# Stacked transformer with global attention, windowed rotary attention and gated feed-forward layers

A Trainium2 kernel in raw Bass, and a series of changes to it. Each change is traced through the code, then its result is given.

After a first stage of full attention over all batches, `layers` walks every later layer as a pipeline of turns, four per batch of 512 tokens, where turn `t` works on tiles `t` to `t + 4` at different stages. The sync engine loads token tiles into `xs` and windows into `xw` from the DRAM buffer `xd`, and `store_tokens` writes finished batches back there for the next layer. The tensor engine transposes, projects into `pool3` and `pool1`, forms scores and sums values. The scalar engine copies, squares and exponentiates, while the vector engine and the pool engine rotate, normalise and add to the residual `x`. Only semaphores order the engines; most are counted once per tile, so turn `t` waits for a count such as `t + 4`.

## The inputs

The reference program's inputs, by name, type and shape:

~~~text
L0_attn_x: float32 [8, 512, 128]
L0_attn_w_qkv: float32 [128, 3072]
L0_attn_w_out: float32 [1024, 128]
L0_attn_b_out: float32 [128]
L0_attn_logit_scale: float32 [16, 1, 1]
L0_ffn_Wqkv: float32 [6, 128, 3072]
L0_ffn_q_scale: float32 [6, 64]
L0_ffn_k_scale: float32 [6, 64]
L0_ffn_Wo: float32 [6, 1024, 128]
L0_ffn_ln_g: float32 [6, 128]
L0_ffn_ln_b: float32 [6, 128]
L0_ffn_W1: float32 [6, 128, 682]
L0_ffn_b1: float32 [6, 682]
L0_ffn_W2: float32 [6, 341, 128]
L0_ffn_b2: float32 [6, 128]
~~~

## The kernel

This version passes the check below. Parts that the changes do not touch are left out, as marked.

~~~python
from contextlib import ExitStack
import numpy as np
import concourse.bass as bass
from concourse import mybir
P = 128
ALU = mybir.AluOpType
ACT = mybir.ActivationFunctionType
F32 = mybir.dt.float32
I32 = mybir.dt.int32
BF16 = mybir.dt.bfloat16
X = mybir.AxisListType.X
DIM = 128
H, DH = 16, 64
PAIRS = H // 2
INNER = H * DH
WIN = 32
KEYS = 2 * WIN
CST = 3 * 128 + KEYS
SEQ = 512
NU = SEQ // P
NW = P // WIN
QK_SCALE = 8.0
MAX_LOG_SCALE = float(np.log(1.0 / 0.01))
NORM_FLOOR = 1e-24
EPS = 1e-5
FH = int(DIM * 4 * 2 / 3)
CH = [P, P, FH - 2 * P]
NC = len(CH)
ONES_ROW = 96
NEG = -1e30
RS = 11
RS_POOL = 12
STEPS = PAIRS * NU
NB_ = 8
FOLD = {(0, 3): 0, (1, 0): 1, (1, 2): 2, (1, 3): 3}
class Turn:
    def __init__(self, l, b, c, v, first=False, last=False):
        self.l, self.b, self.c, self.v, self.first, self.last = l, b, c, v, first, last
        self.static = isinstance(b, int)
        self.t = l * (NB_ * NU) + b * NU + c
        self.f1, self.f2 = l * NB_ + b - 1, l * NB_ + b - 2
        self.ahead = v if not self.static or b < NB_ - 1 else 1 - v
    def has(self, k):
        if not self.static:
            return True
        n = self.b * NU + self.c + k
        return (not self.first or n >= 0) and (not self.last or n < NB_ * NU)
    def ffn(self, d):
        if not self.static:
            return True
        return (not self.first or self.b >= d) and (not self.last or self.b - d < NB_)
    def first_batch(self):
        return self.static and self.b == 0
    def finishes(self):
        return self.last and not (self.static and self.b < 2)
    def turn_of(self, b, c):
        return self.static and self.b == b and self.c == c
    def batch(self, d):
        return (self.b + d) % NB_ if self.static else self.b + d
def build(nc, x_in, consts, a_logit, a_bout, a_wqk, a_wv, a_wo, l_wqk, l_wv, l_wo, l_scale, l_w1, l_w2, l_small, out, xd, accd):
    NB = x_in.shape[0]
    L = l_w1.shape[0]
    NBLK = NB * NU
# ... lines 64 to 66 left out
    with ExitStack() as ctx:
        def sb(name, shape, dt=F32):
            return ctx.enter_context(nc.sbuf_tensor(name, shape, dt))
        credits = {}
        def sem(name, credit=0):
            s = ctx.enter_context(nc.semaphore(name))
            credits[name] = (s, credit)
            return s
        def at(name, n):
            return n + credits[name][1]
# ... lines 77 to 152 left out
        ps = ctx.enter_context(nc.psum_tensor("ps", [P, 8 * 512], F32))
        def bank(n, w=1):
            return ps[:, 512 * n:512 * (n + w)]
# ... lines 156 to 272 left out
        def keys(odd, u):
            rows = slice(odd * DH, (odd + 1) * DH)
            return (kpad[rows].rearrange("p (a s) c -> p a s c", s=2)[:, :, odd, WIN + u * P:WIN + (u + 1) * P],
                    pool2[rows].rearrange("p (h c) -> p h c", h=PAIRS))
        def layers(eng, turn):
            def layer(l, v, first=False, last=False):
                for b in range(-1 if first else 0, 2):
                    for c in range(NU):
                        turn(Turn(l, b, c, v, first, last))
                with eng.Fori(2, NB - 1) as b:
                    for c in range(NU):
                        turn(Turn(l, b, c, v, first, last))
                for b in range(NB - 1, NB + 2 if last else NB):
                    for c in range(NU):
                        turn(Turn(l, b, c, v, first, last))
            layer(0, 0, first=True)
            with eng.Fori(0, L // 2 - 1) as pair:
                layer(pair * 2 + 1, 1)
                layer(pair * 2 + 2, 0)
            layer(L - 1, 1, last=True)
        def periods(b, first, last):
            for a in range(-2 if first else 0, PAIRS + 3 if last else PAIRS):
                yield a, b * PAIRS + a, lambda d, a=a: (not first or a + d >= 0) and (not last or a + d < PAIRS)
        def all_batches(eng, attend):
            attend(0, True, False)
            with eng.Fori(1, NB - 1) as b:
                attend(b, False, False)
            attend(NB - 1, False, True)
        def past(eng, s, n):
            if not (isinstance(n, int) and n <= 0):
                eng.wait_ge(s, n)
        def fold_part(s):
            if s.static and s.b == -1:
                return 0, 0, s.c
            if s.static and not s.last and (s.b, s.c) in FOLD:
                return s.l + 1, 1 - s.v, FOLD[s.b, s.c]
            return None
        def slot(h):
            return h % 2 * PAIRS + h // 2
        def heads(ap, n):
            return ap.rearrange("p (h d) -> p h d", h=n)
        def newton(pool, done, count, root, half, tmp, steps=range(RS_POOL)):
            const = c15[:, 0:root.shape[-1]]
            for step in steps:
                to, a, b, op = ((tmp, root, root, ALU.mult), (tmp, tmp, half, ALU.mult),
                                (tmp, const, tmp, ALU.subtract), (root, root, tmp, ALU.mult))[step % 4]
                if step:
                    pool.wait_ge(done, count * RS_POOL + step)
                nc.gpsimd.tensor_tensor(to, a, b, op).then_inc(done, 1)
        def rsqrt(src, dst, tmp, calls, pre, const):
            steps = [0]
            def link(ins):
                steps[0] += 1
                ins.then_inc(s_rs, 1)
                if steps[0] < RS:
                    nc.vector.wait_ge(s_rs, calls * RS + steps[0])
# ... lines 329 to 337 left out
        def _(sp):
# ... lines 339 to 348 left out
            def layer_row(ap, l):
                return ap[bass.ds(l, 1)].rearrange("a p n -> (a p) n")
            def layer_projection(l, v):
                sp.dma_start(wqkL[v], layer_row(l_wqk, l)).then_inc(s_wq, 16)
            def layer_value_output(l):
                sp.dma_start(wv[:].rearrange("p h d -> p (h d)"), layer_row(l_wv, l)).then_inc(s_wvo, 16)
                sp.dma_start(wo[:].rearrange("p h d -> p (h d)"), layer_row(l_wo, l)).then_inc(s_wvo, 16)
            def layer_scales(l):
                sp.dma_start(qks[:].rearrange("p a d -> p (a d)"),
                             l_scale[bass.ds(l, 1)].rearrange("a n -> (a n)").partition_broadcast(P)).then_inc(s_wqs, 16)
            def layer_up(l):
                sp.dma_start(w1[:], layer_row(l_w1, l)).then_inc(s_w1, 16)
                sp.dma_start(sm[:], layer_row(l_small, l)).then_inc(s_w1, 16)
            def layer_down(l):
                sp.dma_start(w2[:].rearrange("p c d -> p (c d)"), layer_row(l_w2, l)).then_inc(s_w2, 16)
            def store_tokens(b):
                rows = x[:, bass.ds(b * SEQ, SEQ)].rearrange("p (k d) -> p k d", k=NU)
                to = xd[bass.ds(b, 1)].rearrange("a n d -> (a n) d")
                sp.dma_start(to[WIN:WIN + SEQ, 0:DH].rearrange("(k p) d -> p k d", p=P), rows[:, :, 0:DH]).then_inc(s_xd, 16)
                sp.dma_start(to[WIN + 1:WIN + SEQ + 1, DH:DIM].rearrange("(k p) d -> p k d", p=P),
                             rows[:, :, DH:DIM]).then_inc(s_xd, 16)
            sp.dma_start(wqkL[0], a_wqk).then_inc(s_wa, 16)
            sp.dma_start(wv[:].rearrange("p h d -> p (h d)"), a_wv).then_inc(s_wa, 16)
            sp.dma_start(wo[:].rearrange("p h d -> p (h d)"), a_wo).then_inc(s_wa, 16)
            layer_up(0)
            layer_down(0)
            layer_scales(0)
            sp.wait_ge(s_zero, 1)
            for b in range(NB):
                sp.dma_start(xd[b, 0:WIN], zero[:]).then_inc(s_xd, 16)
                sp.dma_start(xd[b, WIN:WIN + 1, DH:DIM], zero[0:1, DH:DIM]).then_inc(s_xd, 16)
            def store_sums(b):
                sp.wait_ge(a_acc, (b + 1) * PAIRS)
                sp.dma_start(accd[:, b * SEQ:(b + 1) * SEQ], acc[:, b * SEQ:(b + 1) * SEQ]).then_inc(s_accd, 16)
            for b in range(NB):
                if b >= 2:
                    store_sums(b - 2)
                sp.wait_ge(a_xcp, at("a_xcp", b + 1))
                store_tokens(b)
            sp.wait_ge(a_p, 2 * NB * PAIRS)
            layer_projection(0, 0)
            store_sums(NB - 2)
            sp.wait_ge(s_xd, 64 * NB)
            sp.wait_ge(f_zero, 1)
            def turn(s):
                c, t = s.c, s.t
                if s.turn_of(-1, 2):
                    store_sums(NB - 1)
                    layer_value_output(0)
                    sp.wait_ge(s_accd, 16 * NB)
                if s.has(4):
                    past(sp, l_y, t)
                    if s.first and s.turn_of(0, 0):
                        sp.wait_ge(l_xt, NU)
                    rows = xd[bass.ds(s.batch(1), 1)].rearrange("a n d -> (a n) d")
                    sp.dma_start(xs[:, c], rows[WIN + c * P:WIN + (c + 1) * P]).then_inc(l_xs[c], 16)
                if c == 2 and s.ffn(2) and not s.finishes():
                    sp.wait_ge(s_xd, 32 * (2 * NB + s.f2 + 1))
                if s.has(3):
                    u = (c + 3) % NU
                    rows = xd[bass.ds(s.batch(c > 0), 1)].rearrange("a n d -> (a n) d")
                    for twice in range(2):
                        for old in range(2):
                            lo = twice * KEYS + (1 - old) * WIN
                            key0 = u * P + (1 - old) * WIN
                            sp.dma_start(xw[lo:lo + WIN, u],
                                         rows[key0:key0 + P].rearrange("(w k) d -> k w d", w=NW)).then_inc(l_xw[u], 16)
                if s.turn_of(0, 0) and not s.last:
                    sp.wait_ge(s_m, (s.l + 1) * NU)
                    layer_value_output(s.l + 1)
                if s.turn_of(0, 3) and not s.last:
                    past(sp, l_pk, s.l * NBLK)
                    layer_projection(s.l + 1, 1 - s.v)
                    sp.wait_ge(s_tab, s.l + 1)
                    layer_scales(s.l + 1)
                if s.turn_of(1, 2) and not s.first:
                    sp.wait_ge(f_o, s.l * NB)
                    layer_down(s.l)
                if s.turn_of(1, 2) and s.last:
                    sp.wait_ge(l_o, s.l * NBLK)
                    sp.dma_start(wm[:], accd[:]).then_inc(s_accr, 16)
                if s.turn_of(NB - 1, 0) and not s.last:
                    sp.wait_ge(f_bs, s.l + 1)
                    layer_up(s.l + 1)
                if c == 1 and s.ffn(2):
                    if s.finishes():
                        b = s.batch(-2)
                        sp.wait_ge(s_fin, b + 1)
                        sp.dma_start(out_dram[bass.ds(b, 1)].rearrange("b p k d -> p (b k) d"),
                                     x[:, bass.ds(b * SEQ, SEQ)].rearrange("p (k d) -> p k d", k=NU)).then_inc(s_out, 16)
                    else:
                        sp.wait_ge(f_x, s.f2 + 1)
                        store_tokens(s.batch(-2))
                if c == 3 and s.has(0):
                    b = s.batch(0)
                    rows = x[:, bass.ds(b * SEQ, SEQ)].rearrange("p (k d) -> p k d", k=NU)
                    sp.wait_ge(l_x, t + 1)
                    sp.dma_start(xsh[:, :, 0:DH], rows[:, :, 0:DH]).then_inc(f_ld, 16)
                    sp.dma_start(xsh[1:P, :, DH:DIM], rows[0:P - 1, :, DH:DIM]).then_inc(f_ld, 16)
                    sp.dma_start(xsh[0:1, 1:NU, DH:DIM], rows[P - 1:P, 0:NU - 1, DH:DIM]).then_inc(f_ld, 16)
# ... lines 449 to 451 left out
        def _(pool):
# ... lines 453 to 455 left out
            def copy_batch(b):
                pool.wait_ge(a_xn, b + 1)
                nc.gpsimd.tensor_copy(x[:, bass.ds(b * SEQ, SEQ)], xnn).then_inc(a_xcp, 1)
            def attend(b, first, last):
                for a, i, has in periods(b, first, last):
                    for j in range(NU):
                        if has(1) and j < 3:
# ... lines 463 to 466 left out
                        if has(0 if j else -1):
                            t, v = i * NU + j - 1, (j - 1) % NU
                            pool.wait_ge(a_rd, t + 1)
                            nc.gpsimd.tensor_tensor(eA[:, v], eA[:, v], ardn[:, v].unsqueeze(2).to_broadcast([P, 2, SEQ]),
                                                    ALU.mult).then_inc(a_pn, 1)
                        if a == 5 and j == 0 and not last:
                            copy_batch(b + 1)
            copy_batch(0)
# ... lines 475 to 477 left out
            def turn(s):
                c, t = s.c, s.t
                if s.has(1):
                    pool.wait_ge(l_rd, t + 2)
                    past(pool, l_pt, t + 1)
                    nc.gpsimd.tensor_tensor(heads(pn[:], H), heads(es[:], H),
                                            rden[:].unsqueeze(2).to_broadcast([P, H, KEYS]), ALU.mult).then_inc(l_p, 1)
                if s.has(3):
                    pool.wait_ge(l_rq, t + 4)
                    nc.gpsimd.tensor_tensor(t1[:, 0:INNER], t1[:, 0:INNER], t2[:, 0:INNER], ALU.add).then_inc(l_rotq, 1)
                    pool.wait_ge(l_rk, t + 4)
                    nc.gpsimd.tensor_tensor(t1[:, INNER:2 * INNER], t1[:, INNER:2 * INNER], t2[:, INNER:2 * INNER],
                                            ALU.add).then_inc(l_rotk, 1)
                    pool.wait_ge(l_gs, t + 4)
                    newton(pool, l_rs, t + 3, rn[:], ss[:], rt[:])
                if c == 0 and s.ffn(1):
                    n = s.f1
                    pool.wait_ge(f_gs, n + 1)
                    newton(pool, f_rs, n, frn[:], fhalf[:], frt[:])
                    past(pool, f_xt, n)
                    nc.gpsimd.tensor_tensor(heads(fnt, NU), xsh[:], agg[:, :, 0:1].to_broadcast([P, NU, DIM]),
                                            ALU.subtract).then_inc(f_dv, 1)
                    pool.wait_ge(f_dv, n + 1)
                    pool.wait_ge(f_rs, (n + 1) * RS_POOL)
                    nc.gpsimd.tensor_tensor(heads(fnt, NU), heads(fnt, NU), frn[:].unsqueeze(2).to_broadcast([P, NU, DIM]),
                                            ALU.mult).then_inc(f_xn, 1)
            layers(pool, turn)
        @block.scalar
        def _(act):
# ... lines 507 to 513 left out
            def copy_tokens(b):
                act.wait_ge(a_xt, b + 1)
                act.activation(xnT[:], ps_a, ACT.Copy).then_inc(a_xtsb, 1)
            def attend(b, first, last):
                for a, i, has in periods(b, first, last):
                    for j in range(NU):
                        if a == 6 and j == 0 and not last:
                            copy_tokens(b + 1)
                        if j == 1 and has(1):
# ... lines 523 to 542 left out
                        if j == 1 and has(2):
                            n = i + 2
                            act.wait_ge(a_qk, n * 2 + 1)
                            past(act, a_ss, n)
                            act.activation(sqA[:, 0:SEQ], qkA[:, a % 2, 0:2].rearrange("p u c -> p (u c)"),
                                           ACT.Square).then_inc(a_sq, 1)
                        if j == 2 and has(2):
                            n = i + 2
                            act.wait_ge(a_p, n * 2 + 2)
                            act.activation(qkA[:, a % 2, 2:4].rearrange("p u c -> p (u c)"), ps_a, ACT.Copy).then_inc(a_qk, 1)
                            act.wait_ge(a_qk, n * 2 + 2)
                            act.activation(sqA[:, SEQ:2 * SEQ], qkA[:, a % 2, 2:4].rearrange("p u c -> p (u c)"),
                                           ACT.Square).then_inc(a_sq, 1)
                        if has(0):
                            t = i * NU + j
                            act.wait_ge(a_nm, t + 1)
                            past(act, a_pt1, t - 3)
                            for h in range(2):
                                e = act.activation(eA[:, j, h], bank(j % 2 * 2 + h), ACT.Exp, bias=anm[:, j, h:h + 1],
                                                   scale=srn[:, a % 2, j, h:h + 1], accum_out=aden[:, j, h:h + 1])
                            e.then_inc(a_e, 1)
            copy_tokens(0)
            all_batches(act, attend)
            def copy_y(odd, src):
                return act.activation(y[:].rearrange("p (a s) (w q) -> p s w a q", s=2, w=NW)[:, odd],
                                      src.rearrange("p (w a q) -> p w a q", w=NW, a=PAIRS), ACT.Copy)
            def gelu(n, c, layer):
                if c == 0:
                    act.wait_ge(f_bs, layer)
                act.wait_ge(f_u, n * NC + (c + 1))
                past(act, f_h, n * NC + c)
                act.activation(fg[0:CH[c], :], bank(7)[0:CH[c], :], ACT.Gelu,
                               bias=b1s[0:CH[c], NC + c:NC + c + 1]).then_inc(f_g, 1)
            def turn(s):
                c, t = s.c, s.t
                if s.has(2):
                    act.wait_ge(l_tq, t + 3)
                    past(act, l_s, t + 2)
                    act.activation(qT[:].rearrange("p h c -> p (h c)"), pool0, ACT.Copy).then_inc(l_qT, 1)
                if s.has(3):
                    act.wait_ge(l_pq, t + 4)
                    past(act, l_ss, t + 3)
                    act.activation(sq[:, 0:INNER], pool3, ACT.Square).then_inc(l_sqq, 1)
                    act.wait_ge(l_pk, t + 4)
                    act.activation(sq[:, INNER:2 * INNER], pool1, ACT.Square).then_inc(l_sqk, 1)
                if s.has(2):
                    act.wait_ge(l_tk, t + 3)
                    act.activation(*keys(0, (c + 2) % NU), ACT.Copy)
                    act.activation(*keys(1, (c + 2) % NU), ACT.Copy).then_inc(l_kT, 1)
                part = fold_part(s)
                if part is not None:
                    n, v, q = part
                    act.wait_ge(s_m, n * NU + q + 1)
                    act.activation(mhL[v][:, q * 4:(q + 1) * 4].rearrange("p h d -> p (h d)"), ps_x, ACT.Copy).then_inc(s_msb, 1)
                if c == 0 and s.ffn(2):
                    gelu(s.f2, 2, None)
                if c == 1 and s.ffn(1):
                    act.wait_ge(f_xt, s.f1 + 1)
                    act.activation(fxn, bank(6), ACT.Copy).then_inc(f_T, 1)
                if c >= 2 and s.ffn(1):
                    gelu(s.f1, c - 2, s.l + (0 if s.first_batch() else 1))
                if s.has(1):
                    act.wait_ge(l_pt, t + 2)
                    past(act, l_y, t + 1)
                    act.activation(pT[:].rearrange("p h c -> p (h c)"), pool2, ACT.Copy).then_inc(l_pT, 1)
                if s.has(4):
                    act.wait_ge(l_xt, t + 5)
                    past(act, l_pk, t + 3)
                    act.activation(xT[:, c % 2], ps_x[:, 0:P], ACT.Copy).then_inc(l_xT, 1)
                if s.has(1):
                    act.wait_ge(l_y, t + 2)
                    past(act, l_o, t + 1)
                    copy_y(0, pool2).then_inc(l_y0sb, 1)
                    copy_y(1, pool0).then_inc(l_y1sb, 1)
                if s.has(2):
                    act.wait_ge(l_sub, t + 3)
                    act.activation(es[:], es[:], ACT.Exp, scale=QK_SCALE).then_inc(l_e, 1)
            act.wait_ge(s_zero, 2)
            layers(act, turn)
        @block.vector
        def _(dve):
            dve.wait_ge(s_ld, 16 * (4 + NB))
            nc.vector.tensor_scalar(sc[:], sc[:], MAX_LOG_SCALE, None, ALU.min).then_inc(s_sc, 1)
            nc.vector.memset(xsh[0:1, 0, DH:DIM], 0.0).then_inc(f_zero, 1)
            nc.vector.memset(fh[DH:P, NC - 1], 0.0).then_inc(s_row, 1)
            dve.wait_ge(s_row, 1)
            nc.vector.memset(fh[ONES_ROW:ONES_ROW + 1, NC - 1], 1.0).then_inc(s_row, 1)
            dve.wait_ge(s_sc, 2)
            with dve.Fori(0, NB) as b:
                for u in range(NU):
                    if u == 0:
                        dve.wait_ge(a_mvc, at("a_mvc", b))
                    stat = nc.vector.bn_stats(st[:, u], acc[:, bass.ds(b * SEQ + u * P, P)])
                stat.then_inc(a_st, 1)
                dve.wait_ge(a_st, b + 1)
                nc.vector.memset(rt[:, 0:NU], 0.0)
                for u in range(NU):
                    stat = nc.vector.bn_aggr(agg[:, u], st[:, u])
                stat.then_inc(a_mv, 1)
                dve.wait_ge(a_mv, at("a_mv", b + 1))
                nc.vector.tensor_copy(mv[:, bass.ds(b * NU, NU)], agg[:]).then_inc(a_mvc, 1)
            dve.wait_ge(a_mvc, at("a_mvc", NB))
            rsqrt((mv[:, :, 1], av[:]), rstd[:], artmp[:], 0, ALU.add, EPS)
            dve.wait_ge(s_rs, RS)
            def normalize_tokens(b):
                tokens = acc[:, bass.ds(b * SEQ, SEQ)]
                dve.wait_ge(a_xcp, at("a_xcp", b))
                past(dve, a_xt, b)
                nc.vector.tensor_tensor(heads(xnn, NU), heads(tokens, NU),
                                        mv[:, bass.ds(b * NU, NU), 0:1].to_broadcast([P, NU, DIM]), ALU.subtract).then_inc(a_dev, 1)
                dve.wait_ge(a_dev, b + 1)
# ... lines 654 to 656 left out
                nc.vector.tensor_tensor(heads(tokens, NU), heads(tokens, NU), boutb[:].unsqueeze(1).to_broadcast([P, NU, DIM]),
                                        ALU.add).then_inc(a_b, 1)
            def attend(b, first, last):
                for a, i, has in periods(b, first, last):
                    for j in range(NU):
                        if j == 0 and has(-3):
# ... lines 663 to 710 left out
                        if j == 3 and has(2):
# ... lines 712 to 717 left out
                            nc.vector.tensor_scalar(arn[:].bitcast(I32), ass[:].bitcast(I32), -0.5,
                                                    float(0x5F3759DF - (1 << 22)), ALU.mult, ALU.add).then_inc(a_gs, 1)
                        if a == 4 and j == 1 and not last:
                            normalize_tokens(b + 1)
            normalize_tokens(0)
# ... lines 723 to 734 left out
            def rotate(i, u, src, done):
                half = slice(i * INNER, (i + 1) * INNER)
                q3, t13, t23 = heads(src, H), heads(t1[:, half], H), heads(t2[:, half], H)
                nc.vector.tensor_tensor(t13, q3, tabl[:, 0, u, i].unsqueeze(1).to_broadcast([P, H, DH]), ALU.mult)
                for lo, hi in ((0, DH // 2), (DH // 2, 0)):
                    sine = nc.vector.tensor_tensor(
                        t23[:, :, lo:lo + DH // 2], q3[:, :, hi:hi + DH // 2],
                        tabl[:, 1, u, i, lo:lo + DH // 2].unsqueeze(1).to_broadcast([P, H, DH // 2]), ALU.mult)
                sine.then_inc(done, 1)
# ... lines 744 to 758 left out
            def gate(n, c):
                dve.wait_ge(f_g, n * NC + (c + 1))
                if c == 0:
                    past(dve, f_o, n)
                nc.vector.scalar_tensor_tensor(out=fh[0:CH[c], c], in0=bank(6)[0:CH[c], :], scalar=b1s[0:CH[c], c:c + 1],
                                               in1=fg[0:CH[c], :], op0=ALU.add, op1=ALU.mult).then_inc(f_h, 1)
# ... lines 765 to 776 left out
            def turn(s):
                c, t = s.c, s.t
                if s.has(1):
                    dve.wait_ge(l_e, t + 2)
                    nc.vector.tensor_reduce(den[:], heads(es[:], H), X, ALU.add).then_inc(l_den, 1)
                    dve.wait_ge(l_den, t + 2)
                    nc.vector.reciprocal(rden[:], den[:]).then_inc(l_rd, 1)
                if s.turn_of(NB - 1, 1) and not s.last:
                    scale_tables(s.l + 1)
                if s.has(3):
                    u = (c + 3) % NU
                    dve.wait_ge(l_sqq, t + 4)
                    past(dve, l_qn, t + 3)
                    rotate(0, u, pool3, l_rq)
                    dve.wait_ge(l_sqk, t + 4)
                    rotate(1, u, pool1, l_rk)
                    nc.vector.tensor_reduce(ss[:], heads(sq[:], 2 * H), X, ALU.add).then_inc(l_ss, 1)
                    dve.wait_ge(l_ss, t + 4)
                    nc.vector.tensor_scalar(ss[:], ss[:], NORM_FLOOR, 0.5, ALU.max, ALU.mult).then_inc(l_fl, 1)
                    dve.wait_ge(l_fl, t + 4)
                    nc.vector.tensor_scalar(rn[:].bitcast(I32), ss[:].bitcast(I32), -0.5, float(0x5F3759DF - (1 << 22)),
                                            ALU.mult, ALU.add).then_inc(l_gs, 1)
                if c == 0 and s.ffn(1):
                    statistics(s.f1)
                if s.has(0):
                    dve.wait_ge(l_o, t + 1)
                    xb = x[:, bass.ds((s.b * NU + c) * DIM, DIM)]
                    nc.vector.tensor_tensor(xb, xb, ps_o, ALU.add).then_inc(l_x, 1)
                if c == 0 and s.ffn(2):
                    gate(s.f2, 2)
                if c == 1 and s.ffn(2):
                    n = s.f2
                    dve.wait_ge(f_o, n + 1)
                    xb = x[:, bass.ds(s.batch(-2) * SEQ, SEQ)]
                    nc.vector.tensor_tensor(xb, xb, bank(7), ALU.add).then_inc(f_x, 1)
                    if s.finishes():
                        dve.wait_ge(f_x, n + 1)
                        dve.wait_ge(s_accr, 16)
                        nc.vector.tensor_tensor(xb, xb, wm[:, bass.ds(s.batch(-2) * SEQ, SEQ)], ALU.add).then_inc(s_fin, 1)
                if s.turn_of(1, 1):
                    ffn_bias(s.l)
                if c >= 2 and s.ffn(1):
                    gate(s.f1, c - 2)
                if s.has(2):
                    dve.wait_ge(l_s, t + 3)
                    nc.vector.tensor_reduce(mx[:], heads(pool1, H), X, ALU.max).then_inc(l_mx, 1)
                    dve.wait_ge(l_mx, t + 3)
                    past(dve, l_p, t + 2)
                    nc.vector.tensor_tensor(heads(es[:], H), heads(pool1, H),
                                            mx[:].unsqueeze(2).to_broadcast([P, H, KEYS]), ALU.subtract).then_inc(l_sub, 1)
                if s.has(3):
                    dve.wait_ge(l_rs, (t + 4) * RS_POOL)
                    dve.wait_ge(l_rotq, t + 4)
                    dve.wait_ge(l_rotk, t + 4)
                    past(dve, l_tk, t + 3)
                    nc.vector.tensor_tensor(heads(qn[:], 2 * H), heads(t1, 2 * H),
                                            rn[:].unsqueeze(2).to_broadcast([P, 2 * H, DH]), ALU.mult).then_inc(l_qn, 1)
# ... lines 834 to 836 left out
        def _(pe):
            def fold(n, q):
                pe.wait_ge(s_wvo, (n + 1) * 32)
                for h in range(H):
                    to = slot(h)
                    if to // 4 == q:
                        rows = slice(h % 2 * DH, (h % 2 + 1) * DH)
                        m = nc.tensor.matmul(ps_x[:, to % 4 * DIM:(to % 4 + 1) * DIM], wv[rows, h // 2], wo[rows, h // 2],
                                             start=True, stop=True)
                m.then_inc(s_m, 1)
            def project(src, i, v, pool):
                for s in range(2):
                    m = nc.tensor.matmul(pool[:, s * 512:(s + 1) * 512], src,
                                         wqkL[v][:, i * INNER + s * 512:i * INNER + (s + 1) * 512], start=True, stop=True)
                return m
            def transposes(i, pool, src):
                for a in range(PAIRS):
                    t = nc.tensor.transpose(pool[:, a * P:(a + 1) * P], src[:, i * INNER + a * P:i * INNER + (a + 1) * P], ident)
                return t
            pe.wait_ge(s_ld, 16 * (4 + NB))
# ... lines 857 to 860 left out
            def transpose_tokens(b):
                pe.wait_ge(a_xn, b + 1)
                for u in range(NU):
                    t = nc.tensor.transpose(ps_a[:, u * P:(u + 1) * P], xnn[:, u * P:(u + 1) * P], ident)
                t.then_inc(a_xt, 1)
            def attend(b, first, last):
                for a, i, has in periods(b, first, last):
                    for j in range(NU):
                        if has(0):
# ... lines 870 to 878 left out
                            m.then_inc(a_s, 1)
                        if a == 6 and j == 0 and not last:
                            pe.wait_ge(a_kT, i + 1)
                            pe.wait_ge(a_vsb, i + 2)
# ... lines 883 to 904 left out
                        if j == 0 and has(1):
                            n = i + 1
                            pe.wait_ge(a_qk, (n + 1) * 2)
                            if has(0):
                                pe.wait_ge(a_kT, n)
                            if a == 6 and not last:
                                pe.wait_ge(a_xtsb, b + 2)
                            for u in range(NU):
# ... lines 913 to 937 left out
                        if j < 2 and has(2):
                            n, c = i + 2, (a + 2) % PAIRS
                            if j == 0:
                                if (a + 2) % PAIRS == 0:
                                    pe.wait_ge(a_xtsb, b + (1 if first and a < 0 else 2))
                                past(pe, a_acc, i - 2)
                                past(pe, a_vsb, n)
# ... lines 945 to 964 left out
            def windows_times(u, pools):
                for w in range(NW):
                    for odd in range(2):
                        rows = slice(odd * KEYS, (odd + 1) * KEYS)
                        m = nc.tensor.matmul(pools[odd][:, w * PAIRS * WIN:(w + 1) * PAIRS * WIN], xw[rows, u, w],
                                             pT[rows, :, w * WIN:(w + 1) * WIN], start=True, stop=True)
                return m
            def ffn_transpose(n):
                pe.wait_ge(f_xn, n + 1)
                past(pe, f_h, n * NC)
                for k in range(NU):
                    t = nc.tensor.transpose(bank(6)[:, k * P:(k + 1) * P], fnt[:, k * P:(k + 1) * P], ident)
                t.then_inc(f_xt, 1)
            def ffn_up(n, c):
                pe.wait_ge(f_T, n + 1)
                past(pe, f_x, n)
                past(pe, f_h, n * NC + c)
                for half in range(2):
                    m = nc.tensor.matmul(bank(6 + half)[0:CH[c], :],
                                         w1s[:, half * FH + c * P:half * FH + c * P + CH[c]], fxn, start=True, stop=True)
                m.then_inc(f_u, 1)
            def ffn_down(n):
                pe.wait_ge(f_h, (n + 1) * NC)
                for k in range(NU):
                    for c in range(NC):
                        rows = P if c < NC - 1 else ONES_ROW + 1
                        m = nc.tensor.matmul(bank(7)[:, k * DIM:(k + 1) * DIM], fh[0:rows, c, k * P:(k + 1) * P],
                                             w2[0:rows, c], start=(c == 0), stop=(c == NC - 1))
                m.then_inc(f_o, 1)
            def ffn_bias(l):
                pe.wait_ge(s_w1, (l + 1) * 32)
                for half in range(2):
                    for c in range(NC):
                        col = half * NC + c
                        m = nc.tensor.matmul(ps_x[0:CH[c], col:col + 1],
                                             w1[:, half * FH + c * P:half * FH + c * P + CH[c]], sm[:, 1:2], start=True, stop=True)
                m.then_inc(f_b, 1)
            def turn(s):
                c, t = s.c, s.t
                part = fold_part(s)
                if s.has(2):
                    pe.wait_ge(l_qn, t + 3)
                    past(pe, l_y1sb, t + 1)
                    if s.has(3):
                        past(pe, l_xT, t + 4)
                    transposes(0, pool0, qn[:]).then_inc(l_tq, 1)
                    past(pe, l_y0sb, t + 1)
                    transposes(1, pool2, qn[:]).then_inc(l_tk, 1)
                if s.has(0):
                    pe.wait_ge(l_y0sb, t + 1)
                    pe.wait_ge(l_y1sb, t + 1)
                    if s.has(2):
                        pe.wait_ge(l_qT, t + 3)
                    if s.turn_of(0, 0):
                        pe.wait_ge(s_msb, (s.l + 1) * NU)
                    for odd in range(2):
                        for h in range(odd, H, 2):
                            m = nc.tensor.matmul(ps_o, y[:, h], mhL[s.v][:, slot(h)], start=(h == 0), stop=(h == H - 1))
                    m.then_inc(l_o, 1)
                if part is not None:
                    n, v, q = part
                    if s.has(2):
                        pe.wait_ge(l_qT, t + 3)
                    past(pe, l_xT, t + 4)
                    fold(n, q)
                if s.turn_of(1, 1):
                    pe.wait_ge(l_qT, t + 3)
                    ffn_bias(s.l)
                if s.has(3):
                    pe.wait_ge(l_rq, t + 4)
                    pe.wait_ge(l_sqq, t + 4)
                if c == 0 and s.ffn(2):
                    ffn_up(s.f2, 2)
                if c == 1 and s.ffn(1):
                    ffn_transpose(s.f1)
                if c == 1 and s.ffn(2):
                    if not (s.static and s.b in (0, 1)):
                        pe.wait_ge(s_w2, (s.l + 1) * 16)
                    ffn_down(s.f2)
                if c >= 2 and s.ffn(1):
                    if s.turn_of(1, 2):
                        pe.wait_ge(f_w, s.l + 1)
                    ffn_up(s.f1, c - 2)
# ... lines 1048 to 1056 left out
                if s.has(4):
                    pe.wait_ge(l_xs[c], (s.l * NB + s.b + 2) * 16)
                    if s.has(2):
                        pe.wait_ge(l_qT, t + 3)
                    past(pe, l_xT, t + 4)
                    if part is not None:
                        n, v, q = part
                        pe.wait_ge(s_msb, n * NU + q + 1)
                    if s.turn_of(1, 1):
                        pe.wait_ge(f_bs, s.l + 1)
                    nc.tensor.transpose(ps_x[:, 0:P], xs[:, c], ident).then_inc(l_xt, 1)
                if s.has(2):
                    u = (c + 2) % NU
                    if s.has(3):
                        pe.wait_ge(l_rk, t + 4)
                        pe.wait_ge(l_sqk, t + 4)
                    else:
                        past(pe, l_sub, t + 2)
                    pe.wait_ge(l_qT, t + 3)
                    pe.wait_ge(l_kT, t + 3)
                    for i in range(2):
                        half = slice(i * KEYS, (i + 1) * KEYS)
                        nc.tensor.matmul(pool1[:, i * 512:(i + 1) * 512], msel[half, 0 if u == 0 else 1],
                                         mask[half].rearrange("p h k -> p (h k)"), start=True, stop=False, skip_group_check=True)
                    for a in range(PAIRS):
                        for w in range(NW):
                            key0 = u * P + w * WIN
                            m = nc.tensor.matmul(pool1[w * WIN:(w + 1) * WIN, a * 2 * KEYS:(a + 1) * 2 * KEYS],
                                                 qT[:, a, w * WIN:(w + 1) * WIN], kpad[:, 2 * a:2 * a + 2, key0:key0 + KEYS],
                                                 start=False, stop=True, skip_group_check=True)
                    m.then_inc(l_s, 1)
                if s.has(1):
# ... lines 1089 to 1092 left out
                    if s.has(4):
                        pe.wait_ge(l_xT, t + 5)
                    windows_times(u, (pool2, pool0)).then_inc(l_y, 1)
                if s.has(4):
                    if c == 0 and s.ffn(2):
                        pe.wait_ge(f_h, (s.f2 + 1) * NC)
                    if c == 1 and s.ffn(1):
                        pe.wait_ge(f_T, s.f1 + 1)
                    if c == 1 and s.ffn(2):
                        pe.wait_ge(f_x, s.f2 + 1)
                    if c >= 2 and s.ffn(1):
                        pe.wait_ge(f_h, s.f1 * NC + (c - 1))
                    pe.wait_ge(l_xT, t + 5)
                    if s.turn_of(NB - 1, 0):
                        pe.wait_ge(s_wq, (s.l + 2) * 16)
                    if s.turn_of(-1, 0):
                        pe.wait_ge(s_wq, 16)
                        pe.wait_ge(a_acc, NB * PAIRS)
                    project(xT[:, c % 2], 0, s.ahead, pool3).then_inc(l_pq, 1)
                    if s.has(2):
                        pe.wait_ge(l_sub, t + 3)
                    else:
                        past(pe, l_rk, t + 4)
                        past(pe, l_sqk, t + 4)
                    project(xT[:, c % 2], 1, s.ahead, pool1).then_inc(l_pk, 1)
            layers(pe, turn)
def constants():
    row = np.arange(P) % KEYS
    r = (row % WIN)[:, None]
    key = np.arange(KEYS)[None, :]
    first = (row >= WIN)[:, None]
    inside = (r <= key) & (key <= r + WIN) & (~first | (key >= WIN))
    mask = np.where(inside, 0.0, NEG)
    q = np.arange(P)[None, :]
    mine = q % WIN == r
    selects = [np.where(first, mine & (q < WIN), mine & (q >= WIN)), mine & ~first]
    half = np.arange(0, DH, 2, dtype=np.float32)
    inv_freq = (np.float32(1.0) / np.float32(10000.0) ** (half / np.float32(DH))).astype(np.float32)
# ... lines 1131 to 1141 left out
def pairs_of_heads(w):
    lead = w.shape[:-2]
    n = w.shape[-1]
    w = w.reshape(*lead, PAIRS, P, n)
    return np.ascontiguousarray(np.moveaxis(w, -3, -2)).reshape(*lead, P, PAIRS * n)
def kernel(**inputs):
# ... lines 1148 to 1152 left out
    L = wqkv.shape[0]
# ... lines 1154 to 1164 left out
    arrays = {
# ... lines 1166 to 1168 left out
        "a_bout": get["L0_attn_b_out"],
        "a_wqk": wqkv_a[:, 0:2 * INNER].reshape(DIM, 2, PAIRS, P).transpose(0, 2, 1, 3).reshape(DIM, 2 * INNER),
        "a_wv": wqkv_a[:, 2 * INNER:],
        "a_wo": pairs_of_heads(get["L0_attn_w_out"]),
        "l_wqk": wqkv[:, :, 0:2 * INNER],
# ... lines 1174 to 1182 left out
    aps = {k: nc.dram_tensor(f"in_{k}", v.shape, F32, kind="ExternalInput").ap() for k, v in arrays.items()}
    out = nc.dram_tensor("out_0_dram", x_in.shape, F32, kind="ExternalOutput").ap()
    xd = nc.dram_tensor("tokens_dram", [x_in.shape[0], WIN + SEQ + WIN, DIM], F32, kind="Internal").ap()
    accd = nc.dram_tensor("sums_dram", [P, x_in.shape[0] * SEQ], F32, kind="Internal").ap()
# ... lines 1187 to 1190 left out
~~~

## The check

Each version is built for the chip and then run in the instruction-level simulator with its race detector on. The run must end, and the outputs must be finite and agree with the reference within bounds. A version can fail by a data race (a PSUM bank conflict among them), a semaphore race, a deadlock, NaN or inf, wrong values, a read of memory that it has not written, or a refusal by the build. The simulator fills memory that was never written with NaN and refuses most reads of bytes that still belong to an earlier tile.

## Change 1, to the kernel above

~~~diff
--- before.py
+++ after.py
@@ -398,12 +398,8 @@
                     sp.wait_ge(s_accd, 16 * NB)
                 if s.has(4):
                     past(sp, l_y, t)
-                    if s.first and s.turn_of(0, 0):
-                        sp.wait_ge(l_xt, NU)
                     rows = xd[bass.ds(s.batch(1), 1)].rearrange("a n d -> (a n) d")
                     sp.dma_start(xs[:, c], rows[WIN + c * P:WIN + (c + 1) * P]).then_inc(l_xs[c], 16)
-                if c == 2 and s.ffn(2) and not s.finishes():
-                    sp.wait_ge(s_xd, 32 * (2 * NB + s.f2 + 1))
                 if s.has(3):
                     u = (c + 3) % NU
                     rows = xd[bass.ds(s.batch(c > 0), 1)].rearrange("a n d -> (a n) d")
@@ -575,6 +571,10 @@
                                bias=b1s[0:CH[c], NC + c:NC + c + 1]).then_inc(f_g, 1)
             def turn(s):
                 c, t = s.c, s.t
+                if s.has(3):
+                    act.wait_ge(l_pk, t + 4)
+                    past(act, l_ss, t + 3)
+                    act.activation(sq[:, INNER:2 * INNER], pool1, ACT.Square).then_inc(l_sqk, 1)
                 if s.has(2):
                     act.wait_ge(l_tq, t + 3)
                     past(act, l_s, t + 2)
@@ -617,6 +617,10 @@
                 if s.has(2):
                     act.wait_ge(l_sub, t + 3)
                     act.activation(es[:], es[:], ACT.Exp, scale=QK_SCALE).then_inc(l_e, 1)
+                if s.has(4):
+                    act.wait_ge(l_pq, t + 5)
+                    past(act, l_ss, t + 4)
+                    act.activation(sq[:, 0:INNER], pool3, ACT.Square).then_inc(l_sqq, 1)
             act.wait_ge(s_zero, 2)
             layers(act, turn)
         @block.vector
@@ -1005,8 +1009,7 @@
                 if s.has(2):
                     pe.wait_ge(l_qn, t + 3)
                     past(pe, l_y1sb, t + 1)
-                    if s.has(3):
-                        past(pe, l_xT, t + 4)
+                    past(pe, l_xT, t + 4)
                     transposes(0, pool0, qn[:]).then_inc(l_tq, 1)
                     past(pe, l_y0sb, t + 1)
                     transposes(1, pool2, qn[:]).then_inc(l_tk, 1)
~~~

The change adds a second Square for each half of `sq`, drops the sync engine's `l_xt` and `s_xd` waits inside `turn`, and makes the `l_xT` wait before `transposes` unconditional under `s.has(2)`. Two things are to be checked: whether `l_xT` reaches `t + 4` in the last layer's final turns, and whether `l_sqq` and `l_sqk` rise once per turn.

`l_xT` rises once per `s.has(4)` turn, 32 per layer and 32L in all. In the last layer at `b * NU + c` = 29, `s.has(2)` tests 31 < 32 and holds, `s.has(3)` fails, and the wait now asks for `t + 4` = 32L + 1. That count never comes, so the tensor engine would stop there.

Each tile now gets two Squares per half, so `l_sqq` and `l_sqk` rise twice and `sq` is rewritten with no wait on either count between.

An earlier fault lies in `xs`. In turn -4 the tensor engine waits for `l_xs[0]` ≥ 16 and transposes `xs[:, 0]`, but first `fold(0, 0)` needs `s_wvo` 32, which the sync engine issues only in turn -2. After that the sync engine waits for `s_accd` alone. At turn 0, `past(sp, l_y, 0)` is no wait, so it loads batch 1 into `xs[:, 0]`, taking `l_xs[0]` to 32. Nothing orders this write against the transpose, which can read batch 1's rows. That transpose feeds the first projection, which every Square follows, so this race precedes the other two faults.

Verdict: it fails with a data race.

Result: the version failed with a data race.

~~~text
RaceCondition: Single-core race (core 0)
READ(xs) without proper synchronization with prior op WRITE(xs) that updates l_xs0 to 32, but this READ only waited on l_xs0 >= 16. The prior op is SDMA packets on HWDGE queue of SP (qSPDynamicHW) engines 0,1,2,3,4,5,6,7,8,9,10,11,12,13,14,15 (#78 on engine 0).
Prior Instruction I-153 :  SP DMACopy out=[dt.float32@xs_set:[[512, 128], [1, 128]]] in=[dt.float32@tokens_dram_set+77824:[[128, 128], [1, 128]]] queue=qSPDynamicHW mode=Copy oob_is_err=True cce_op=AluOpType.bypass single_packet=False ant_dge_precooked=True  update:S[l_xs0]+=16
[cut]
~~~

## Change 2, to the kernel above

~~~diff
--- before.py
+++ after.py
@@ -402,8 +402,6 @@
                         sp.wait_ge(l_xt, NU)
                     rows = xd[bass.ds(s.batch(1), 1)].rearrange("a n d -> (a n) d")
                     sp.dma_start(xs[:, c], rows[WIN + c * P:WIN + (c + 1) * P]).then_inc(l_xs[c], 16)
-                if c == 2 and s.ffn(2) and not s.finishes():
-                    sp.wait_ge(s_xd, 32 * (2 * NB + s.f2 + 1))
                 if s.has(3):
                     u = (c + 3) % NU
                     rows = xd[bass.ds(s.batch(c > 0), 1)].rearrange("a n d -> (a n) d")
@@ -575,17 +573,14 @@
                                bias=b1s[0:CH[c], NC + c:NC + c + 1]).then_inc(f_g, 1)
             def turn(s):
                 c, t = s.c, s.t
+                if s.has(3):
+                    act.wait_ge(l_pk, t + 4)
+                    past(act, l_ss, t + 3)
+                    act.activation(sq[:, INNER:2 * INNER], pool1, ACT.Square).then_inc(l_sqk, 1)
                 if s.has(2):
                     act.wait_ge(l_tq, t + 3)
                     past(act, l_s, t + 2)
                     act.activation(qT[:].rearrange("p h c -> p (h c)"), pool0, ACT.Copy).then_inc(l_qT, 1)
-                if s.has(3):
-                    act.wait_ge(l_pq, t + 4)
-                    past(act, l_ss, t + 3)
-                    act.activation(sq[:, 0:INNER], pool3, ACT.Square).then_inc(l_sqq, 1)
-                    act.wait_ge(l_pk, t + 4)
-                    act.activation(sq[:, INNER:2 * INNER], pool1, ACT.Square).then_inc(l_sqk, 1)
-                if s.has(2):
                     act.wait_ge(l_tk, t + 3)
                     act.activation(*keys(0, (c + 2) % NU), ACT.Copy)
                     act.activation(*keys(1, (c + 2) % NU), ACT.Copy).then_inc(l_kT, 1)
@@ -617,6 +612,10 @@
                 if s.has(2):
                     act.wait_ge(l_sub, t + 3)
                     act.activation(es[:], es[:], ACT.Exp, scale=QK_SCALE).then_inc(l_e, 1)
+                if s.has(4):
+                    act.wait_ge(l_pq, t + 5)
+                    past(act, l_ss, t + 4)
+                    act.activation(sq[:, 0:INNER], pool3, ACT.Square).then_inc(l_sqq, 1)
             act.wait_ge(s_zero, 2)
             layers(act, turn)
         @block.vector
~~~

The change moves the Square of `pool1` to the start of the scalar-engine `turn` and that of `pool3` to the end of the preceding one, and drops the `s_xd` wait at `c == 2`. Two things are to be checked: whether `xs` and `xw` loads follow the landing of `store_tokens` writes in `xd`, and whether `l_sqq` still counts one Square per turn without a circular wait.

`store_tokens(s.batch(-2))` is issued at `c == 1` of some turn T. The Trainium skill, in "DMA: Bandwidth & Descriptors", states that an SDMA engine's semaphore increment lands only after every earlier write from that engine. Turn T+1's load of `xs[:, c]` spans 128 partitions, hence all 16 engines, so its full 16 on `l_xs[c]` shows that the store landed. The tensor engine waits for that count in turn T+1 before `windows_times` takes `l_y` to T + 3. The stored batch is next loaded by `xs` in turn T+19, behind `past(sp, l_y, t)` for T + 19, and by `xw` from T+20. Both follow the landing, and so does the next write of the stored `x` columns, the `l_x` addition in turn T+23.

The Square of `pool3` now occurs once, under `s.has(4)`, taking `l_sqq` to `t + 5`. Turn t's waits for `t + 4` are met by the end of turn t-1, whose `has(4)` tests the same index as `has(3)`. This Square waits for `l_pq` `t + 5` and `l_ss` `t + 4`. Those need `l_sqq` only to `t + 4`, and `l_sqk` `t + 4` comes from the start of this turn. The count `t + 5` is first awaited in turn t+1, so no circle closes.

Verdict: it passes the check.

Result: the version passed the check.

## Change 3, to the kernel above

~~~diff
--- before.py
+++ after.py
@@ -402,8 +402,6 @@
                         sp.wait_ge(l_xt, NU)
                     rows = xd[bass.ds(s.batch(1), 1)].rearrange("a n d -> (a n) d")
                     sp.dma_start(xs[:, c], rows[WIN + c * P:WIN + (c + 1) * P]).then_inc(l_xs[c], 16)
-                if c == 2 and s.ffn(2) and not s.finishes():
-                    sp.wait_ge(s_xd, 32 * (2 * NB + s.f2 + 1))
                 if s.has(3):
                     u = (c + 3) % NU
                     rows = xd[bass.ds(s.batch(c > 0), 1)].rearrange("a n d -> (a n) d")
~~~

The change removes the sync engine's wait on `s_xd` in turns with `c == 2` and leaves everything else in place. Two things are to be checked: whether the next layer's `xs` and `xw` loads from `xd` remain ordered after the `store_tokens` writes of those rows, and whether the store's read of `x` ends before the vector engine's next `l_x` addition overwrites it.

At `c == 1` of turn T the sync engine stores batch b-2 to `xd`. `xs` next loads that batch in turn T+19 and `xw` in turn T+20. Between the store and these loads, turn T+1 issues an `xs` load of 128 partitions, which uses all 16 SDMA engines. By "DMA: Bandwidth & Descriptors" of the Trainium skill, each engine consumes a ring in order, and its semaphore increment is a strongly ordered write behind all its earlier writes. The full count on `l_xs[2]` thus includes the landing of the store. The tensor engine waits for that count before its own `l_y` increment to T + 3, and the load in turn T+19 first waits for `l_y` ≥ T + 19. The loads read finished rows.

The stored columns of `x` were last written by the addition that raises `f_x`, and `sp.wait_ge(f_x, s.f2 + 1)` precedes the store. The next writer is the `l_x` addition in turn T+23, behind `dve.wait_ge(l_o, t + 1)`. The tensor engine raises that `l_o` 22 turns after its wait on `l_xs[2]`. A store whose writes have landed has finished reading `x`, so the addition overwrites nothing still needed.

Verdict: it passes the check.

Result: the version passed the check.
